# A change to a kernel

A Trainium2 kernel in raw Bass. Each change is traced through the code before it is run; then its result is given, and at the end why.

## The inputs

From the reference program:

~~~python
kernel_name = 'mk_flamingo_gated_d1_seqx_r4_26d503'
~~~

The reference program's inputs, by name, type and shape:

~~~text
x: float32 [4, 512, 512]
ctx_1024: float32 [4, 512, 256]
g_xattn: float32 [1]
g_ffn: float32 [1]
L0_xattn_in_proj_w: float32 [512, 256]
L0_xattn_conv_w: float32 [512, 4]
L0_xattn_conv_b: float32 [512]
L0_xattn_x_proj_w: float32 [48, 512]
L0_xattn_dt_proj_w: float32 [512, 16]
L0_xattn_dt_proj_b: float32 [512]
L0_xattn_A_log: float32 [512, 16]
L0_xattn_D: float32 [512]
L0_ffn_gate_weight: float32 [64, 512]
L0_ffn_inv_mapping: int32 [8, 8]
L0_ffn_mask_up_W: float32 [8, 512, 8]
L0_ffn_gate_W: float32 [8, 352, 512]
L0_ffn_gate_qa: float32 [8, 8, 8, 512]
L0_ffn_gate_qb: float32 [8, 8, 352, 8]
L0_ffn_gate_scale: float32 [8, 352]
L0_ffn_up_W: float32 [8, 352, 512]
L0_ffn_up_qa: float32 [8, 8, 8, 512]
L0_ffn_up_qb: float32 [8, 8, 352, 8]
L0_ffn_up_scale: float32 [8, 352]
L0_ffn_down_W: float32 [8, 512, 352]
L0_ffn_down_qa: float32 [8, 8, 8, 352]
L0_ffn_down_qb: float32 [8, 8, 512, 8]
L0_ffn_down_scale: float32 [8, 512]
L0_ffn_sh_gate_W: float32 [704, 512]
L0_ffn_sh_up_W: float32 [704, 512]
L0_ffn_sh_down_W: float32 [512, 704]
~~~

## The kernel

This version passes the check below. Parts that the changes do not touch are left out, as marked.

~~~python
from contextlib import ExitStack
import concourse.bass as bass
from concourse import mybir
F32 = mybir.dt.float32
F32R = mybir.dt.float32r
I32 = mybir.dt.int32
ALU = mybir.AluOpType
ACT = mybir.ActivationFunctionType
AX_X = mybir.AxisListType.X
P = 128
B, L, H = 4, 512, 512
HC = H // P
LC = L // P
DM = 256
NS, DR, TAPS = 16, 16, 4
NF, NK, NR = 8, 8, 8
# ... lines 17 to 19 left out
I = 352
# ... lines 21 to 28 left out
PRE_IN, PRE_XP, PRE_DT, PRE_ALL = 0, 2 * H, 3 * H, 4 * H
# ... lines 30 to 32 left out
C_ID, C_MA, C_MB, C_E, C_AL, C_CW, C_CB, C_DB, C_D, C_GW, C_GX, C_GF, C_IO, C_ALL = (
    0, 128, 129, 130, 162, 226, 242, 246, 250, 254, 510, 511, 512, 513)
def gated_ssm_moe(nc, x, ctxT, gu, dd, pre, rr, cst, inv, out):
    with ExitStack() as ctx:
        def sb(name, shape, dt=F32):
            return ctx.enter_context(nc.sbuf_tensor(name, shape, dt))
# ... lines 39 to 42 left out
        NB = NX * B
# ... lines 44 to 57 left out
        tile_of = {"gm0": gm[0], "gm1": gm[1], "gm2": gm[2], "dw": dwt, "dq": dqt, "qa": qat, "qb": qbn}
        width = {"gm0": PW[0], "gm1": PW[1], "gm2": PW[2], "dw": RAW, "dq": Q_D, "qa": HC * P, "qb": I}
        raw = [sb("raw%d" % k, [P, RAW]) for k in range(2)]
        with nc.sbuf_tensor("pr", [P, 2, PRE_ALL], F32R) as pr:
            pass
        raw += [sb("raw%d" % k, [P, RAW]) for k in (2, 3)]
        sb("pr_rest", [P, 2 * PRE_ALL - 2 * RAW])
        scr = {k: dram("scr_" + k, [NX if k[0] == "g" or k == "dw" else NF, P, 2 * width[k]]) for k in tile_of}
        scr_pr = dram("scr_pr", [P, 2 * PRE_ALL])
        scr_gq = dram("scr_gq", [NF, P, GQ])
        w_d = dram("w_d", [B, NE, L])
        ws_d = dram("ws_d", [NE, NR, L])
        bc_d = dram("bc_d", [B, NS, 2, L])
        cs = sb("cs", [P, C_GW + 3])
        pm = sb("pm", [NE, NE])
        a_neg = cs[:, C_AL:C_AL + HC * NS]
        cwh, cbh = sb("cwh", [P, HC * TAPS]), sb("cbh", [P, HC])
        gwx = sb("gwx", [P, HC, 3 * NE], F32R)
        sel2 = sb("sel2", [P, NE])
# ... lines 77 to 82 stand in the diff
        aw, dawf = sb("aw", [P, L]), sb("dawf", [P, L])
        inv_f = dawf[0:NE, 0:NE]
        awt, aw_h = sb("awt", [P, 4, L], F32R), sb("aw_h", [P, L], F32R)
        a_g, a_u, aw_g, aw_u = awt[:, 0], awt[:, 1], awt[:, 2], awt[:, 3]
        wsm = sb("wsm", [P, L], F32R)
        daw_s = sb("daw_s", [P, L], F32R)
        tt = sb("tt", [P, 2, L])
        muT = tt[:].rearrange("p a l -> p (a l)")[:, 0:HC * 3 * HALF].rearrange("p (c n) -> p c n", c=HC)
        hhl = sb("hhl", [P, 2, IC, L], F32R)
        hh, hl = hhl[:, 0], hhl[:, 1]
        delta, du = sb("delta", [P, HC, L]), sb("du", [P, HC, L])[:]
        yx = sb("yx", [P, HC, L + TAPS - 1])
# ... lines 95 to 103 stand in the diff
        sc = sb("sc", [P, LC, NE + 2])
        m8 = sb("m8", [P, LC, 8])
# ... lines 106 to 110 left out
        flat = ring[:, 2, 0:LC * NE].rearrange("p (g k) -> p g k", k=NK)
        fz = ring[:, 2, LC * NE:2 * LC * NE].rearrange("p (g k) -> p g k", k=NK)
        soft2 = wr[:, 1].rearrange("p (c a n) -> p c a n", c=LC, a=2)
        wdT = ring[0:NE, 2]
        wT = aw[0:NE, :]
        ss = wsm[:]
        ctx_raw = ring[:, 0:2]
        hold = [dqt[:].rearrange("p a n -> p (a n)")[:, m * L:(m + 1) * L] for m in range(HC - 1)]
        hold.append(qbx[:].rearrange("p a n -> p (a n)")[:, 0:L])
        ctx_h, ctx_l = hold[0:2], hold[2:4]
        u_h, u_l = [a_g, a_u, daw_s[:], aw_g], hold
        s_r, s_st = ring[:, 3].bitcast(F32R), a_g
        gw = ring[:, 3, 0:HC * NE].rearrange("p (c n) -> p c n", c=HC)
        inv_i = ring[0:NE, 3, HC * NE:HC * NE + NE].bitcast(I32)
# ... lines 125 to 131 left out
        xflat = xx[1][:].rearrange("p c l -> p (c l)")
        pre_raw = rep.rearrange("p n a l -> p (n a l)")[:, 0:PRE_ALL]
        rflat, gflat = rep.rearrange("p n a l -> p (n a l)"), ring.rearrange("p n l -> p (n l)")
        raw_0 = [
            ("gm0", 1, rflat[:, 0:1024], -1, -1, -1, -1), ("gm1", 1, rflat[:, 1024:2048], -1, -1, -1, -1),
            ("gm2", 1, rflat[:, 2048:2816], -1, -1, -1, -1), ("dw", 1, gflat[:, 0:1536], -1, -1, -1, -1),
            ("gm0", 2, xflat[:, 0:1024], -1, -1, 5, 6), ("gm1", 2, xflat[:, 1024:2048], -1, -1, 9, 10),
            ("gm2", 2, xflat[:, 0:768], 4, -1, 13, 14), ("qa", 2, xflat[:, 1536:2048], 5, -1, 16, 17),
# ... lines 140 to 146 stand in the diff
        b_q, b_g0, b_u0, b_g1, b_u1, b_d, b_a0, b_a1 = [bank("b_" + n) for n in
                                                        ("q", "g0", "u0", "g1", "u1", "d", "a0", "a1")]
        bg, bu = [b_g0, b_g1, b_g0], [b_u0, b_u1, b_u0]
        ba = [b_a0, b_a1]
        four = [b_g0, b_u0, b_g1, b_u1]
        b_yt = [b_a0, b_a1, b_d, b_q]
        ident = cs[:, C_ID:C_ID + P]
# ... lines 154 to 167 left out
        act_s0, pool_s0, pool_sc0, dma_pst, dma_prl = (
            sem(n) for n in ("act_s0", "pool_s0", "pool_sc0", "dma_pst", "dma_prl"))
        dma_rep = [sem("dma_rep%d" % k) for k in range(NREP)]
        dma_t = {k: sem("dma_" + k) for k in tile_of}
        dma_st = {k: sem("st_" + k) for k in tile_of}
        set_dve, set_act, act_gw = (sem(n) for n in ("set_dve", "set_act", "act_gw"))
# ... lines 174 to 183 left out
        act_da, pool_dbu, dve_scan, dve_p, pool_y, pe_ys = (
            sem(n) for n in ("act_da", "pool_dbu", "dve_scan", "dve_p", "pool_y", "pe_ys"))
# ... lines 186 to 188 left out
        dve_u, act_u, pool_ul, pe_xd, act_sr, act_bc, dve_s, pe_dt, act_abs, act_relu = (
            sem(n) for n in ("dve_u", "act_u", "pool_ul", "pe_xd", "act_sr", "act_bc", "dve_s", "pe_dt", "act_abs",
                             "act_relu"))
        dve_ul, dve_relu, dve_nx = (sem(n) for n in ("dve_ul", "dve_relu", "dve_nx"))
# ... lines 193 to 202 left out
        def need(eng, s_, v):
            if v > 0:
                eng.wait_ge(s_, v)
        def dt_bank(nb, m):
            return four[m] if nb == 0 else ba[(m + 1) % 2]
# ... lines 208 to 226 left out
        piece, slot_of, use_of, before = {}, [], [], []
# ... lines 228 to 256 left out
        def ready(eng, kind, s):
            if from_scratch(s):
                eng.wait_ge(dma_t[kind], loaded(kind, s))
            elif s == 0:
                eng.wait_ge(pool_s0, place_0[kind, 0] + 1)
            else:
                eng.wait_ge(lo_done[slot_of[piece[kind, s]]], use_of[piece[kind, s]])
# ... lines 264 to 277 left out
        def _(sp):
# ... lines 279 to 287 left out
            def raw_load(k):
                kind, s = in_order[k]
                if before[k] >= 0:
                    sp.wait_ge(lo_done[slot_of[k]], use_of[k] - 1)
                elif slot_of[k] < 2:
                    sp.wait_ge(pe_gp, 2 * NF)
                else:
                    sp.wait_ge(pe_dt, 2 * HC)
                    sp.wait_ge(dma_pst, 16)
                src = raw_of(kind, w_index(s))
                dst = raw[slot_of[k]]
                if kind[0] == "g":
                    dst = dst[:, 0:width[kind]].rearrange("p (a i) -> p a i", a=2 * HC)
                elif kind == "dq":
                    dst = dst[:, 0:D_ALL - D_QA]
                elif kind == "qb":
                    dst = dst[:, 0:2 * I]
                else:
                    dst = dst[:, 0:width[kind]]
                sp.dma_start(dst, src).then_inc(dma_raw[slot_of[k]], 16)
            def raw_load_0(n):
# ... lines 309 to 317 left out
                elif n > 5:
                    sp.wait_ge(pool_s0, gone + 1)
# ... lines 320 to 343 left out
            def store_0(n):
                sp.wait_ge(pool_s0, n + 1)
# ... lines 346 to 368 left out
            def stage(e, j):
                need(sp, pe_gp, 2 * (e - 1) + j + 1)
                sp.dma_start(raw[j][:, 0:HC * I], gu[e][:, j * HC * I:(j + 1) * HC * I]).then_inc(dma_stg[j], 16)
            def stage_mu(e):
                need(sp, pe_mu, e)
                sp.dma_start(stg_mu, rr[e][:, R_MU:R_MU + H]).then_inc(dma_mu, 16)
            def stage_qa(e):
                need(sp, pe_gq, e)
# ... lines 377 to 380 left out
            def gqa_load(s):
                r = rho(s)
                need(sp, pe_qa, r)
# ... lines 384 to 392 left out
            def w_load(s):
                r, b, e = rho(s), s // NX, s % NX - 2
                k = r % 2
                need(sp, dve_dawf, r - 1)
                need(sp, pe_qa, r)
                sp.wait_ge(dma_wst, 64 * (b + 1))
                src = w_d[b][e * NK:(e + 1) * NK, :].unsqueeze(1).broadcast_to([NK, NR, L])
# ... lines 400 to 420 left out
            def load_x(nb):
                if nb > 0:
                    sp.wait_ge(act_d_u, HC * (nb + 1))
                    sp.wait_ge(dve_du, 2 * (nb + 1))
# ... lines 425 to 431 stand in the diff
            def store_out(b):
                for k, tc in enumerate(DONE):
                    sp.wait_ge(dve_dn, LC * (NX * (b + 1) - 1) + k + 1)
                    sp.dma_start(out[b][tc * P:(tc + 1) * P, :], xx[b % 2][:, tc, :]).then_inc(dma_out, 16)
            sp.dma_start(cs[:, 0:C_GW], cst[:, 0:C_GW]).then_inc(dma_cst, 16)
            sp.dma_start(cs[:, C_GW:C_GW + 3], cst[:, C_GX:C_ALL]).then_inc(dma_cst, 16)
            sp.dma_start(gw, cst[:, C_GW:C_GX].rearrange("p (c n) -> p c n", c=HC)).then_inc(dma_cst, 16)
# ... lines 439 to 441 left out
            load_x(0)
            stage_mu(0)
            stage(0, 0)
            stage(0, 1)
# ... lines 446 to 449 left out
            sp.dma_start(ws_d[:, 3:NR, :], ss[0:NE].bitcast(F32).unsqueeze(1).broadcast_to([NE, NR - 3, L])
# ... lines 451 to 453 left out
            for e in range(1, NF):
                stage_mu(e)
                stage(e, 0)
# ... lines 457 to 466 stand in the diff
                if e == 5:
                    raw_load_0(10)
                    raw_load_0(11)
                    store_0(9)
                if e == 7:
# ... lines 472 to 481 stand in the diff
                    raw_load_0(8)
                    store_0(6)
                    store_0(7)
                elif e == 6:
# ... lines 486 to 490 left out
            sp.dma_start(scr_pr, pr[:].bitcast(F32).rearrange("p a n -> p (a n)")).then_inc(dma_pst, 16)
# ... lines 492 to 496 left out
                    stores[0] += 1
            def next_pieces(s, kinds):
# ... lines 499 to 505 stand in the diff
            for s in range(NB):
                b, i = divmod(s, NX)
                if i == 0 and b > 0:
                    store_out(b - 1)
                if s > 0:
                    next_pieces(s, ("dw",))
                if i > 2:
                    next_pieces(s, ("dq",))
                if s == NX - 1:
                    stores_to(len(in_order) - 1)
# ... lines 516 to 527 stand in the diff
                    w_store(b)
                    if b < B - 1:
                        sp.wait_ge(pe_xd, b + 2)
                    w_load(s + 1)
                    aw_load(s + 1)
                    next_pieces(s + 1, ("gm2",))
# ... lines 534 to 539 stand in the diff
                    next_pieces(s + 1, ("qa", "gm0", "gm1", "gm2"))
# ... lines 541 to 546 stand in the diff
                        load_ctx(b + 2)
            store_out(B - 1)
            sp.wait_ge(dma_out, 16 * LC * B)
        @block.tensor
        def _(pe):
            mm = nc.tensor.matmul
            def in_proj(nb, ms):
# ... lines 554 to 556 left out
                for m in ms:
# ... lines 558 to 560 left out
                    for c in range(DM // P):
                        o = PRE_IN + c * H + m * P
                        for w, v in three(pr[:, 0, o:o + P], pr[:, 1, o:o + P], ctx_h[c], ctx_l[c]):
                            i = mm(ba[m % 2][:], w, v, start=(n == 0), stop=(n == 5))
                            n += 1
                    i.then_inc(pe_in, 1)
            def x_proj(nb):
# ... lines 568 to 577 stand in the diff
                        n += 1
                i.then_inc(pe_xd, 1)
            def dt_proj(nb, ms):
                pe.wait_ge(dve_s, nb + 1)
                for m in ms:
                    if m == 1:
                        pe.wait_ge(act_bc, nb + 1)
                    if m >= 2 and nb > 0:
# ... lines 586 to 592 stand in the diff
                    pe.wait_ge(dve_y3, HC * nb + dc + 1)
                    for lc in range(LC):
                        i = nc.tensor.transpose(b_yt[lc][:, dc * P:(dc + 1) * P], du[:, dc, lc * P:(lc + 1) * P], ident)
                        if dc == HC - 1:
                            i.then_inc(pe_yt, 1)
            def xn_transposed_0():
                for k, tc in enumerate((0, 2, 1, 3)):
                    pe.wait_ge(dve_nx if tc >= 2 else act_nx, tc % 2 + 1)
                    for hc in range(HC):
                        i = nc.tensor.transpose(b_yt[hc][:, tc * P:(tc + 1) * P],
                                                delta[:, tc, hc * P:(hc + 1) * P], ident)
                        if k == LC - 1:
                            i.then_inc(pe_xnT, 1)
            def xn_transposed(nb, hcs):
                pe.wait_ge(act_nx, LC * nb + 2)
                for hc in hcs:
                    if hc >= 2:
                        pe.wait_ge(dve_xnl, HC * nb + hc - 1)
                    for tc in range(LC):
                        i = nc.tensor.transpose(ba[hc % 2][:, tc * P:(tc + 1) * P],
                                                delta[:, tc, hc * P:(hc + 1) * P], ident)
                    i.then_inc(pe_xnT, 1)
            def logits_T(b):
                if b > 0:
                    pe.wait_ge(dve_dn, LC * NX * b)
                else:
                    pe.wait_ge(act_gw, 3)
                n = 0
                for c in range(HC):
                    for w, v in ((gwx[:, c, 0:2 * NE], xn_h[:, c]), (gwx[:, c, NE:3 * NE], xn_l[:, c])):
                        i = mm(b_q[:], w, v, start=(n == 0), stop=(n == 2 * HC - 1))
                        n += 1
                i.then_inc(pe_lgT, 1)
            def logits(b):
                pe.wait_ge(act_lgT, b + 1)
                for tc in range(LC):
                    i = mm(b_q[:, tc * NE:(tc + 1) * NE], lgT[:, tc * P:(tc + 1) * P], sel2[:], start=True, stop=True)
                i.then_inc(pe_lg, 1)
            def weights_transposed(b):
                pe.wait_ge(dve_rt, ROUTE_STEPS * (b + 1))
                for tc in range(LC):
                    i = mm(b_q[0:NE, tc * P:(tc + 1) * P], wd[:, tc, :], ident, start=True, stop=True)
                i.then_inc(pe_wdT, 1)
            def places(b):
                pe.wait_ge(act_wdT, b + 1)
                for tc in range(LC):
                    i = mm(b_q[:, tc * NE:(tc + 1) * NE], wdT[:, tc * P:(tc + 1) * P], pm[:], start=True, stop=True)
                i.then_inc(pe_fl, 1)
            def soft_transposed(b):
                pe.wait_ge(dve_ft, FLAT_STEPS * (b + 1))
                for tc in range(LC):
                    i = nc.tensor.transpose(b_q[:, tc * P:(tc + 1) * P],
                                            soft2[:, tc, :, :].rearrange("p a k -> p (a k)"), ident)
                i.then_inc(pe_sT, 1)
            def mask_T(e):
                pe.wait_ge(dma_mu, 16 * (e + 1))
                need(pe, dve_gq, e)
                for c in range(HC):
                    i = nc.tensor.transpose(b_d[:, c * P:(c + 1) * P], stg_mu[:, c * P:(c + 1) * P], ident)
                i.then_inc(pe_mu, 1)
            def mask_products(e, k):
                if k == 0:
                    pe.wait_ge(act_mu, e + 1)
                if k == 4:
                    pe.wait_ge(dma_mq, 16 * (e + 1))
                    for c in range(HC):
                        i = mm(b_d[:, I:GQ], muT[:, c, 0:P], stg_qa[:, c * P:(c + 1) * P],
                               start=(c == 0), stop=(c == HC - 1), skip_group_check=True)
                    i.then_inc(pe_gq, 1)
                    return
                j = k // 2
                pe.wait_ge(dma_stg[j], 16 * (e + 1))
                for c in (2 * (k % 2), 2 * (k % 2) + 1):
                    cols = slice(0, P) if j == 0 else slice(HALF, 3 * HALF)
                    i = mm(b_d[:, 0:I], muT[:, c, cols], raw[j][:, c * I:(c + 1) * I],
                           start=(j == 0 and c == 0), stop=(j == 1 and c == HC - 1), skip_group_check=True)
                if k % 2:
                    i.then_inc(pe_gp, 1)
# ... lines 671 to 727 left out
            def qa_mask(s):
# ... lines 729 to 731 left out
                mm(b_q[:], gqa[:], wsm[:], start=False, stop=True).then_inc(pe_qa, 1)
# ... lines 733 to 772 left out
            def adapter_b(s, tc):
                t = slice(tc * P, (tc + 1) * P)
                mm(down_bank(s, tc)[:], daw_s[:, t], dqt[:, 0, QA:Q_D], start=False, stop=True).then_inc(pe_dn, 1)
# ... lines 776 to 867 left out
                    down(s, tc, (2,))
                    adapter_b(s, tc)
# ... lines 870 to 893 stand in the diff
            for b in range(B):
                more = b < B - 1
# ... lines 896 to 900 left out
        def _(act):
            def f(out_, in_, func, **k):
                return nc.scalar.activation(out_, in_, func, **k)
            def rounded(out_, in_):
                return f(out_, in_, ACT.Copy)
            def hi(kind, s):
                k = piece[kind, s]
# ... lines 908 to 911 left out
                need(act, dma_st[kind], stored(kind) * stored_before(kind, s))
                rounded(tile_of[kind][:, 0], raw[slot_of[k]][:, 0:width[kind]]).then_inc(act_hi[slot_of[k]], 1)
            def hi_0(n):
# ... lines 915 to 918 left out
                if n >= 4 and (kind[0] == "g" or kind == "dw"):
                    act.wait_ge(dma_st[kind], stored(kind) * (1 if s == 2 else 2))
                rounded(tile_of[kind][:, 0], src[:, 0:width[kind]]).then_inc(act_s0, 1)
            def exp_tile(nb, T):
                t = 64 * nb + T
                need(act, dve_scan, t - 1)
# ... lines 925 to 928 left out
            def rep_load(nb, n):
                N = NS * nb + n
                need(act, pool_dbu, 4 * (N - NREP + 1))
                need(act, act_c, N - NREP + 1)
                if N < NREP:
                    act.wait_ge(pool_s0, 3)
                act.wait_ge(dma_bc, 32 * (nb + 1))
                act.dma_start(rep[:, N % NREP], bc_d[nb][n].partition_broadcast(P)).then_inc(dma_rep[N % NREP], 16)
            def c_copy(nb, n):
                N = NS * nb + n
                act.wait_ge(dma_rep[N % NREP], 16 * (N // NREP + 1))
                need(act, dve_p, 4 * N)
                if n == 0 and nb > 0:
                    act.wait_ge(dve_dn, LC * (NX * (nb - 1) + 2))
                f(c_bank(nb)[:], rep[:, N % NREP, 1], ACT.Copy).then_inc(act_c, 1)
# ... lines 944 to 951 left out
            def round_ctx(nb):
                act.wait_ge(dma_ctx, 16 * (nb + 1))
                if nb > 0:
                    need(act, pe_dn, LC * NX * (nb - 1))
# ... lines 956 to 959 left out
            def in_evac(nb, ms):
                need(act, dve_y3, HC * nb)
# ... lines 962 to 966 left out
            def conv_tanh(nb, ms):
                act.wait_ge(pe_in, HC * (nb + 1))
                for m in ms:
                    act.wait_ge(dve_cv, 12 * nb + 6 * (m // 2) + 4 + m % 2 + 1)
                    f(du[:, m, :], delta[:, m, :], ACT.Tanh).then_inc(act_tc, 1)
            def u_hi(nb, ms):
                for m in ms:
                    act.wait_ge(dve_u, HC * nb + m + 1)
                    rounded(u_h[m], u_of(nb)[:, m, :]).then_inc(act_u, 1)
            def state_rows(nb):
                act.wait_ge(pe_xd, nb + 1)
                rounded(s_r, ba[0][:]).then_inc(act_sr, 1)
                f(bcs, ba[0][0:HALF, :], ACT.Copy).then_inc(act_bc, 1)
                act.wait_ge(act_bc, nb + 1)
                for k in range(2):
                    act.dma_start(bc_d[nb][:, k, :], bcs[DR + k * NS:DR + (k + 1) * NS, :]).then_inc(dma_bc, 16)
            def dt_evac(nb, ms):
                for m in ms:
                    act.wait_ge(pe_dt, HC * nb + m + 1)
                    bias = cs[:, C_DB + m:C_DB + m + 1]
                    f(du[:, m, :], dt_bank(nb, m)[:], ACT.Abs, bias=bias).then_inc(act_abs, 1)
                    if nb > 0:
                        f(delta[:, m, :], dt_bank(nb, m)[:], ACT.Relu, bias=bias).then_inc(act_relu, 1)
            def exp_abs(nb):
                for q in range(2):
                    act.wait_ge(act_abs, HC * nb + 2 * (q + 1))
                    f(du[:, half[q], :], du[:, half[q], :], ACT.Exp, scale=-1.0).then_inc(act_ev, 1)
            def log_w(nb):
                for q in range(2):
                    act.wait_ge(dve_w, 8 * nb + q + 1)
                    f(y[:, half[q], :], w_e[q], ACT.Ln).then_inc(act_ln, 1)
            def d_u(nb, ms):
                for m in ms:
                    act.wait_ge(dve_w, 8 * nb + 5 + m // 2 if nb > 0 else 4 + 3 * (m // 2))
                    f(y[:, m, :], u_of(nb)[:, m, :], ACT.Copy, scale=cs[:, C_D + m:C_D + m + 1]).then_inc(act_d_u, 1)
            def root(u):
                act.wait_ge(dve_st, STAT_STEPS * u + 5)
                f(st[:, 1, :], st[:, 0, :], ACT.Sqrt).then_inc(act_sqrt, 1)
# ... lines 1005 to 1010 left out
            def tanh_z(nb, c):
                act.wait_ge(act_zn, LC * nb + c + 1)
                act.wait_ge(dma_bc, 32 * (nb + 1))
                need(act, dve_z, LC * nb + c)
                need(act, dve_daw, NF * (nb - 1) + (4 if c < 2 else 5))
                f(zt[:], z[:, c], ACT.Tanh).then_inc(act_tz, 1)
# ... lines 1017 to 1021 left out
            def xn_hi(nb, hcs):
                need(act, pe_gu, IC * NX * nb)
# ... lines 1024 to 1044 left out
            def mu_copy(e):
                act.wait_ge(pe_mu, e + 1)
                need(act, pe_gq, e)
                f(muT[:, :, HALF:P].rearrange("p c (k r) -> p c k r", r=NR)[:, :, :, 0:3],
                  b_d[:].rearrange("p (c a r) -> p c a r", c=HC, r=NR)[:, :, 0:NK, 0:3], ACT.Copy).then_inc(act_mu, 1)
            def gq_round(e):
                act.wait_ge(pe_gq, e + 1)
                need(act, dma_gqs, 16 * (e - 1))
                rounded(gq_st[e % 2], b_d[:, 0:GQ]).then_inc(act_gq, 1)
            def tanh(s, m):
# ... lines 1055 to 1057 left out
                f(tt[0:w, m % 2, :], bg[m][0:w, :], ACT.Tanh, scale=0.5).then_inc(act_tanh, 1)
# ... lines 1059 to 1069 left out
            def place_hi(s):
                if s >= NX:
                    act.wait_ge(pe_gu, IC * s)
                    act.wait_ge(act_aw, rho(s) + 1)
                    for rows, g_ in ((slice(0, HALF), 0), (slice(HALF, P), 1)):
                        act.dma_start(awt[rows, g_:4:2].bitcast(F32),
                                      aw_h[rows].bitcast(F32).unsqueeze(1).broadcast_to([HALF, 2, L])).then_inc(dma_awt, 16)
# ... lines 1077 to 1133 left out
            def routed(b, e):
# ... lines 1135 to 1142 left out
                if split_here:
                    hi("dw", s)
# ... lines 1145 to 1149 left out
                if more and e == 0:
                    log_w(nb)
# ... lines 1152 to 1156 left out
                if more and e == 3:
                    root(2 * nb)
# ... lines 1159 to 1176 left out
                if more and e == NF - 1:
                    root(2 * nb + 1)
# ... lines 1179 to 1199 left out
            f(a_neg, cs[:, C_AL:C_AL + HC * NS], ACT.Exp).then_inc(set_act, 1)
            f(tgx[:], cs[:, C_GW:C_GW + 1], ACT.Tanh).then_inc(set_act, 1)
            round_ctx(0)
            act.wait_ge(dma_pre, 16)
            rounded(pr[:, 0, 0:PRE_XP], pre_raw[:, 0:PRE_XP]).then_inc(act_pre, 1)
            rounded(pr[:, 0, PRE_XP:PRE_ALL], pre_raw[:, PRE_XP:PRE_ALL]).then_inc(act_pre, 1)
            act.wait_ge(set_dve, SETUP_DVE)
# ... lines 1207 to 1243 stand in the diff
                if T in (8, 12, 16, 20):
                    tanh_z(0, (T - 8) // 4)
            root(1)
            norm_x1(0, (0, 1))
            xn_hi(0, range(HC))
            for b in range(B):
                shared_0(b, b < B - 1)
                shared_1(b, b < B - 1)
# ... lines 1252 to 1254 left out
        def _(pool):
# ... lines 1256 to 1258 left out
            def lo_piece(kind, s):
                k = piece[kind, s]
# ... lines 1261 to 1265 left out
            def lo_0(n, part):
# ... lines 1267 to 1272 left out
                if part == parts_0(n) - 1:
                    i.then_inc(pool_s0, 1)
            def scale_0(n):
# ... lines 1276 to 1279 left out
                v.tensor_tensor(q, q, s_, ALU.mult).then_inc(pool_sc0, 1)
            def scale(kind, s):
                k = piece[kind, s]
# ... lines 1283 to 1285 left out
                v.tensor_tensor(q, q, s_, ALU.mult).then_inc(pool_scale, 1)
# ... lines 1287 to 1290 left out
            def u_lo(nb, ms):
                for m in ms:
                    pool.wait_ge(act_u, HC * nb + m + 1)
                    lo(u_l[m], u_of(nb)[:, m, :], u_h[m]).then_inc(pool_ul, 1)
            def dbu(nb, T):
                t, N = 64 * nb + T, NS * nb + T // 4
                if T == 0 or T == 2:
                    pool.wait_ge(dve_du, 2 * nb + T // 2 + 1)
# ... lines 1299 to 1308 stand in the diff
                pool.wait_ge(dve_p, 64 * nb + T + 1)
                if T >= 4:
                    pool.wait_ge(pool_y, 64 * (nb - 1) + T - 3)
                yd = y[:, T % 4, :]
                v.tensor_tensor(yd, yd, ring[:, T % NRING], ALU.add).then_inc(pool_y, 1)
            ctx_lo(0)
# ... lines 1315 to 1327 stand in the diff
                    if T == raw_0[n][4]:
                        scale_0(n)
# ... lines 1330 to 1336 left out
            for b in range(B - 1):
                nb = b + 1
                ctx_lo(nb)
                u_lo(nb, range(HC))
# ... lines 1341 to 1369 left out
        def _(dve):
# ... lines 1371 to 1384 left out
            def lo_piece(kind, s):
                k = piece[kind, s]
                t = tile_of[kind]
                dve.wait_ge(act_hi[slot_of[k]], use_of[k])
# ... lines 1389 to 1400 stand in the diff
            def steps(nb, Ts):
                for T in Ts:
# ... lines 1403 to 1413 left out
            def scales(u, half_):
# ... lines 1415 to 1417 left out
                step(tt_(st[:, 3, :], st[:, 0, :], st[:, 2, :], ALU.mult))
                step(tt_(st[:, 4, :], st[:, 1, :], st[:, 3, :], ALU.add))
                step(v.reciprocal(st[:, 5, :], st[:, 4, :]))
                step(v.tensor_scalar(st[:, 6, :], st[:, 5, :], 1.0 if half_ else 2.0, None, ALU.mult))
                step(stt(st[:, 7, :], mv[:, :, 0], -1.0, st[:, 6, :], ALU.mult, ALU.mult))
            def conv(nb, pair):
                for j in range(TAPS - 1):
                    k = TAPS - 2 - j
                    for m in (2 * pair, 2 * pair + 1):
                        w = cwh[:, m * TAPS + k:m * TAPS + k + 1]
                        src = yx[:, m, k:k + L]
                        if j == 0:
                            dve.wait_ge(act_cv, HC * nb + m + 1)
                        else:
                            dve.wait_ge(dve_cv, 12 * nb + 6 * pair + 2 * (j - 1) + m % 2 + 1)
                        stt(delta[:, m, :], src, w, delta[:, m, :], ALU.mult, ALU.add).then_inc(dve_cv, 1)
            def make_u(nb, ms):
                if nb >= 2:
                    dve.wait_ge(dma_out, 16 * LC * (nb - 1))
                for m in ms:
                    dve.wait_ge(act_tc, HC * nb + m + 1)
                    stt(u_of(nb)[:, m, :], du[:, m, :], 1.0, delta[:, m, :], ALU.add, ALU.mult).then_inc(dve_u, 1)
            def lo_state(nb):
                dve.wait_ge(act_bc, nb + 1)
                stt(s_st, s_r.bitcast(F32), mlo[:], ba[0][:], ALU.mult, ALU.add).then_inc(dve_s, 1)
            def one_plus(nb):
                for q in range(2):
                    dve.wait_ge(act_ev, 2 * nb + q + 1)
                    v.tensor_scalar(w_e[q], du[:, half[q], :], 1.0, None, ALU.add).then_inc(dve_w, 1)
            def rest_of_w(nb):
                for q in range(2):
                    dve.wait_ge(act_ln, 2 * nb + q + 1)
                    stt(w_e[q], w_e[q], 1.0, du[:, half[q], :], ALU.subtract, ALU.subtract).then_inc(dve_w, 1)
# ... lines 1451 to 1458 left out
            def delta_u(nb):
                dve.wait_ge(dve_w, 8 * nb + 8)
                tt_(du, delta[:], u_of(nb)[:], ALU.mult).then_inc(dve_du, 2)
            def u_lo_0(ms):
                for m in ms:
                    dve.wait_ge(act_u, m + 1)
                    lo(u_l[m], u_of(0)[:, m, :], u_h[m]).then_inc(dve_ul, 1)
# ... lines 1466 to 1470 left out
            def softplus_0(q):
                dve.wait_ge(act_ln, q + 1)
                stt(w_e[q], w_e[q], 1.0, du[:, half[q], :], ALU.subtract, ALU.subtract).then_inc(dve_w, 1)
# ... lines 1474 to 1479 left out
                tt_(du[:, half[q], :], delta[:, half[q], :], u_of(0)[:, half[q], :], ALU.mult).then_inc(dve_du, 1)
# ... lines 1481 to 1485 left out
            def gate_z(nb, c):
                dve.wait_ge(act_tz, LC * nb + c + 1)
                stt(z[:, c], zt[:], 1.0, z[:, c], ALU.add, ALU.mult).then_inc(dve_z, 1)
            def gated(nb):
# ... lines 1490 to 1492 left out
                for dc in range(HC):
                    if nb == 0:
                        dve.wait_ge(pe_ys, 61 + dc)
                    src = four[dc][:] if nb == 0 else y[:, dc, :]
                    tt_(du[:, dc, :], src, z[:, dc], ALU.mult).then_inc(dve_y3, 1)
            def add_ssm(nb):
                for lc in range(LC):
                    dve.wait_ge(pe_yt, LC * nb + lc + 1)
                    xt = xx[nb % 2][:, lc, :]
                    stt(xt, b_yt[lc][:], tgx[:], xt, ALU.mult, ALU.add).then_inc(dve_x1, 1)
# ... lines 1503 to 1544 left out
            def soft_lo(b):
                dve.wait_ge(act_wT, b + 1)
                stt(ss, ss.bitcast(F32), mlo[:], b_q[:], ALU.mult, ALU.add).then_inc(dve_ss, 1)
            def hidden(s, m, mid=()):
# ... lines 1549 to 1551 left out
                stt(t, t, 1.0, bg[m][0:w, :], ALU.add, ALU.mult).then_inc(dve_g2, 1)
                dve.wait_ge(dve_g2, IC * s + m + 1)
                stt(t, t, 0.5, bu[m][0:w, :], ALU.mult, ALU.mult).then_inc(dve_h, 1)
# ... lines 1555 to 1558 left out
            def add_down(s, ks=range(LC)):
# ... lines 1560 to 1562 left out
                for k in ks:
# ... lines 1564 to 1567 left out
                    stt(xt, down_bank(s, tc)[:], s_, xt, ALU.mult, ALU.add).then_inc(dve_dn, 1)
            def aw_first(s):
# ... lines 1570 to 1573 left out
                tt_(aw[:], b_q[:], wr[:, r % 2], ALU.mult).then_inc(dve_aw, 1)
# ... lines 1575 to 1580 left out
            def daw_first(s):
                r = rho(s)
                dve.wait_ge(pe_a, r + 1)
                tt_(dawf[:], b_g0[:], wr[:, r % 2], ALU.mult).then_inc(dve_dawf, 1)
# ... lines 1585 to 1587 left out
            def gq_split(e):
                dve.wait_ge(act_gq, e + 1)
                g_ = gq_st[e % 2]
                stt(g_, g_.bitcast(F32), mr1[:], b_d[:, 0:GQ], ALU.mult, ALU.add).then_inc(dve_gq, 1)
# ... lines 1592 to 1692 left out
            v.tensor_scalar(cwh[:], cs[:, C_CW:C_CW + HC * TAPS], 0.5, None, ALU.mult).then_inc(set_dve, 1)
            v.tensor_scalar(cbh[:], cs[:, C_CB:C_CB + HC], 0.5, None, ALU.mult).then_inc(set_dve, 1)
            v.tensor_copy(inv_f, inv_i).then_inc(set_dve, 1)
            v.tensor_reduce(mr1[:], ident.rearrange("p (a r) -> p a r", r=NR)[:, :, 1], AX_X, ALU.add).then_inc(set_dve, 1)
            v.tensor_reduce(mlo[:], ident[:, HALF:P], AX_X, ALU.add).then_inc(set_dve, 1)
            tt_(sel2[:], ident[:, 0:NE], ident[:, NE:P], ALU.add).then_inc(set_dve, 1)
            dve.wait_ge(set_dve, 10)
            v.tensor_scalar(pm[:], inv_f, cs[0:NE, C_GW + 2:C_GW + 3], None, ALU.is_equal).then_inc(set_dve, 1)
            v.tensor_scalar(mr1[:], mr1[:], -1.0, None, ALU.mult).then_inc(set_dve, 1)
            v.tensor_scalar(mlo[:], mlo[:], -1.0, None, ALU.mult).then_inc(set_dve, 1)
            dve.wait_ge(set_act, 1)
            v.tensor_scalar(a_neg, a_neg, -1.0, None, ALU.mult).then_inc(set_dve, 1)
            dve.wait_ge(act_pre, 1)
            lo(pr[:, 1, 0:PRE_XP], pre_raw[:, 0:PRE_XP], pr[:, 0, 0:PRE_XP]).then_inc(dve_lo_in, 1)
            dve.wait_ge(dma_x, 16)
# ... lines 1708 to 1732 stand in the diff
            gated(0)
            add_ssm(0)
            variances(1)
# ... lines 1736 to 1738 left out
            for b in range(B):
                shared_0(b, b < B - 1)
                shared_1(b, b < B - 1)
# ... lines 1742 to 1744 left out
def kernel(**inputs):
# ... lines 1746 to 1784 left out
    xp[:, 0:DR + 2 * NS] = xp[:, HALF:HALF + DR + 2 * NS] = m["x_proj_w"].T
    dt = np.zeros((P, H), f32)
    dt[0:DR] = dt[HALF:HALF + DR] = m["dt_proj_w"].T
# ... lines 1788 to 1790 left out
    cst = np.concatenate([
        np.eye(P), 1 * (i % NR == 0) - 1 * ((i < HALF) & (i % NR == 1)), (i < HALF) & (i % NR == 1), i % HALF == DR + j,
# ... lines 1793 to 1807 left out
~~~

## The check

Each version is built for the chip and then run in the instruction-level simulator with its race detector on. The run must end, and the outputs must be finite and agree with the reference within bounds. A version can fail by a data race, a semaphore race, a deadlock, NaN or inf, wrong values, a read of memory that it has not written, or a refusal by the build. The simulator fills memory that was never written with NaN and refuses most reads of bytes that still belong to an earlier tile.

## Change 1, to the kernel above

~~~diff
--- before.py
+++ after.py
@@ -77,6 +77,8 @@
         mr1, mlo = sb("mr1", [P, 1]), sb("mlo", [P, 1])
         tgx, tgf = sb("tgx", [P, 1]), sb("tgf", [P, 1])
         xx = [sb("xx%d" % k, [P, LC, H]) for k in range(2)]
+        with nc.sbuf_tensor("ring_0", [P, 2 * HC, L], F32) as ring_0:
+            pass
         xnb = sb("xnb", [P, 2, HC, L], F32R)
         xn_h, xn_l = xnb[:, 0], xnb[:, 1]
         wr = sb("wr", [P, 2, L])
@@ -95,9 +97,11 @@
         y = yx[:, :, TAPS - 1:]
         z = sb("z", [P, HC, L])[:]
         zt = dawf
-        NREP, NRING = 3, 4
+        NREP, NRING, NRING_0 = 3, 4, 2 * HC
         rep = sb("rep", [P, NREP, 2, L])[:]
         ring = sb("ring", [P, NRING, L])[:]
+        def ring_at(nb, T):
+            return ring_0[:, T % NRING_0] if nb == 0 else ring[:, T % NRING]
         bst, mv = sb("bst", [P, LC, 6]), sb("mv", [P, LC, 2])
         st = sb("st", [P, 8, LC])
         mx = sb("mx", [P, LC])
@@ -140,7 +144,7 @@
             ("dq", 2, xflat[:, 0:1408], 6, 20, 21, 22), ("dw", 2, xflat[:, 0:1536], 8, -1, 28, 29),
             ("qb", 2, xflat[:, 1344:2048], 9, 36, 37, 38), ("gm0", 0, xflat[:, 0:1024], 9, -1, 40, 41),
             ("gm1", 0, xflat[:, 1024:2048], 10, -1, 44, 45), ("gm2", 0, xflat[:, 0:768], 11, -1, 48, 49),
-            ("dw", 0, xflat[:, 512:2048], 13, -1, 55, 57)]
+            ("dw", 0, xflat[:, 512:2048], 13, -1, 63, 62)]
         place_0 = {(k_, s_): n_ for n_, (k_, s_) in enumerate((q_[0], q_[1]) for q_ in raw_0)}
         def bank(name):
             return ctx.enter_context(nc.psum_tensor(name, [P, 512], F32))
@@ -425,7 +429,8 @@
                 sp.dma_start(xx[nb % 2][:], x[nb].rearrange("(c p) h -> p c h", p=P)).then_inc(dma_x, 16)
             def load_ctx(nb):
                 if nb == 1:
-                    sp.wait_ge(pe_ys, 64)
+                    sp.wait_ge(pool_s0, 4)
+                    sp.wait_ge(dve_s, 1)
                 elif nb > 1:
                     sp.wait_ge(pool_y, 64 * (nb - 1))
                 sp.dma_start(ctx_raw, ctxT[nb].rearrange("p (c l) -> p c l", c=DM // P)).then_inc(dma_ctx, 16)
@@ -457,10 +462,10 @@
                 if e == 3:
                     raw_load_0(7)
                     store_0(5)
+                stage(e, 1)
                 if e == 6:
                     raw_load_0(12)
                     store_0(10)
-                stage(e, 1)
                 if e == 4:
                     raw_load_0(9)
                     store_0(8)
@@ -472,10 +477,9 @@
                     raw_load_0(14)
                     store_0(13)
                 stage_qa(e)
-                if e == 1:
+                if e == 2:
                     raw_load_0(4)
                     raw_load_0(5)
-                elif e == 2:
                     raw_load_0(6)
                     store_0(4)
                 elif e == 3:
@@ -499,7 +503,7 @@
                 for kind in kinds:
                     if from_scratch(s):
                         load(kind, s)
-                    else:
+                    elif before[piece[kind, s]] >= 0:
                         k = piece[kind, s]
                         stores_to(before[k])
                         raw_load(k)
@@ -516,12 +520,13 @@
                     sp.dma_start(pr[:].bitcast(F32).rearrange("p a n -> p (a n)"), scr_pr).then_inc(dma_prl, 16)
                 if i == 0 and b == 0:
                     load_ctx(1)
-                if i == 3 and b < B - 1:
-                    load_x(b + 1)
                 if s + 1 == NB:
                     break
                 if i == 0:
                     next_pieces(s + 1, ("gm0", "gm1", "gm2"))
+                    if b == 0:
+                        raw_load(0)
+                        raw_load(1)
                 elif i == 1:
                     gqa_load(s + 1)
                     next_pieces(s + 1, ("qa", "gm0", "gm1"))
@@ -534,6 +539,9 @@
                     gq_load(s + 1)
                     next_pieces(s + 1, ("qb",))
                     next_pieces(s + 1, ("dq",))
+                    if b == 0:
+                        raw_load(2)
+                        raw_load(3)
                 elif i < NX - 1:
                     w_load(s + 1)
                     gqa_load(s + 1)
@@ -541,6 +549,8 @@
                     gq_load(s + 1)
                     next_pieces(s + 1, ("qb",))
                     aw_load(s + 1)
+                    if i == 3 and b < B - 1:
+                        load_x(b + 1)
                 else:
                     next_pieces(s + 1, ("gm0", "gm1", "gm2"))
                     if b + 2 < B:
@@ -568,10 +578,10 @@
                 pe.wait_ge(act_cv, HC * (nb + 1))
                 n = 0
                 for c in range(HC):
-                    if nb == 0 and c > 0:
-                        pe.wait_ge(dve_ul, c)
+                    if nb == 0:
+                        pe.wait_ge(dve_ul, c + 1)
                     else:
-                        pe.wait_ge(pool_ul, max(1, HC * nb - 3 + c + 1))
+                        pe.wait_ge(pool_ul, HC * (nb - 1) + c + 1)
                     o = PRE_XP + c * P
                     for w, v in three(pr[:, 0, o:o + P], pr[:, 1, o:o + P], u_h[c], u_l[c]):
                         i = mm(ba[0][:], w, v, start=(n == 0), stop=(n == 11))
@@ -586,7 +596,7 @@
                         relu_done(pe, nb, m - 1)
                     o = PRE_DT + m * P
                     mm(dt_bank(nb, m)[:], pr[:, 0, o:o + P], s_st, start=True, stop=False)
-                    mm(dt_bank(nb, m)[:], pr[0:DR, 1, o:o + P], s_st[0:DR, :], start=False, stop=True
+                    mm(dt_bank(nb, m)[:], pr[:, 1, o:o + P], s_st, start=False, stop=True
                        ).then_inc(pe_dt, 1)
             def y_transposed(nb):
                 for dc in range(HC):
@@ -870,24 +880,30 @@
             pe.wait_ge(set_dve, SETUP_DVE)
             pe.wait_ge(dve_lo_in, 1)
             in_proj(0, range(HC))
+            mask_T(0)
+            for k in range(2):
+                mask_products(0, k)
             pe.wait_ge(pool_lo_x, 1)
             x_proj(0)
+            mask_products(0, 2)
             dt_proj(0, range(HC))
-            mask_T(0)
+            for k in (3, 4):
+                mask_products(0, k)
+            mask_T(1)
             for k in range(5):
-                mask_products(0, k)
+                mask_products(1, k)
             for T in range(64):
-                e, p = T // 9 + 1, T % 9
-                if e < NF and p == 0:
+                e, p = T // 10 + 2, T % 10
+                if e < NF and p == 2:
                     mask_T(e)
-                if e < NF and 2 <= p < 7:
-                    mask_products(e, p - 2)
+                if e < NF and 4 <= p < 9:
+                    mask_products(e, p - 4)
                 if T < HC:
                     pe.wait_ge(act_d_u, T + 1)
                     pe.wait_ge(dve_relu, HC)
                     mm(four[T][:], ident, y[:, T, :], start=True, stop=False, skip_group_check=True)
                 pe.wait_ge(dve_p, T + 1)
-                mm(four[T % 4][:], ident, ring[:, T % NRING], start=False, stop=(T >= 60),
+                mm(four[T % 4][:], ident, ring_at(0, T), start=False, stop=(T >= 60),
                    skip_group_check=True).then_inc(pe_ys, 1)
             y_transposed(0)
             xn_transposed_0()
@@ -1207,37 +1223,37 @@
             rounded(gwx[:, :, NE:2 * NE], gw).then_inc(act_gw, 1)
             rounded(gwx[:, :, 2 * NE:3 * NE], aw[:, 0:HC * NE].rearrange("p (c n) -> p c n", c=HC)).then_inc(act_gw, 1)
             rounded(ss, aw[:]).then_inc(act_z0, 1)
-            root(0)
-            f(tgf[:], cs[:, C_GW + 1:C_GW + 1 + 1], ACT.Tanh).then_inc(set_act, 1)
             in_evac(0, range(HC))
             conv_tanh(0, (0, 1))
+            mu_copy(0)
             hi_0(0)
             hi_0(1)
             conv_tanh(0, (2, 3))
             u_hi(0, range(HC))
             hi_0(2)
             hi_0(3)
+            root(0)
+            f(tgf[:], cs[:, C_GW + 1:C_GW + 1 + 1], ACT.Tanh).then_inc(set_act, 1)
             state_rows(0)
             dt_evac(0, range(HC))
             exp_abs(0)
+            log_w(0)
+            gq_round(0)
             for n in range(NREP):
                 rep_load(0, n)
-            log_w(0)
-            mu_copy(0)
             d_u(0, (0, 1))
             exp_tile(0, 0)
+            mu_copy(1)
             for T in range(64):
                 exps(0, (T,))
                 if T == 0:
                     d_u(0, (2, 3))
                 if T == 4:
                     norm_z(0)
-                if T % 9 == 2 and T // 9 + 1 < NF:
-                    mu_copy(T // 9 + 1)
-                if T == 1:
-                    gq_round(0)
-                if T % 9 == 0 and T > 0:
-                    gq_round(T // 9)
+                if T % 10 == 1:
+                    gq_round(T // 10 + 1)
+                if T % 10 == 3 and T // 10 + 2 < NF:
+                    mu_copy(T // 10 + 2)
                 for n in range(4, len(raw_0)):
                     if T == raw_0[n][5]:
                         hi_0(n)
@@ -1299,10 +1315,10 @@
                 if T % 4 == 0:
                     pool.wait_ge(dma_rep[N % NREP], 16 * (N // NREP + 1))
                 if nb == 0:
-                    need(pool, pe_ys, T - NRING + 1)
+                    need(pool, pe_ys, T - NRING_0 + 1)
                 elif T >= NRING:
                     pool.wait_ge(pool_y, 64 * (nb - 1) + T - NRING + 1)
-                v.tensor_tensor(ring[:, T % NRING], du[:, T % 4, :], rep[:, N % NREP, 0], ALU.mult).then_inc(pool_dbu, 1)
+                v.tensor_tensor(ring_at(nb, T), du[:, T % 4, :], rep[:, N % NREP, 0], ALU.mult).then_inc(pool_dbu, 1)
             def add_y(nb, T):
                 if T == 0:
                     pool.wait_ge(act_d_u, HC * (nb + 1))
@@ -1315,13 +1331,13 @@
             pool.wait_ge(act_pre, 2)
             o = slice(PRE_XP, PRE_ALL)
             lo(pr[:, 1, o], pre_raw[:, o], pr[:, 0, o]).then_inc(pool_lo_x, 1)
-            u_lo(0, (0,))
+            pool.wait_ge(dve_ul, HC)
             for n in range(4):
                 lo_0(n, 0)
             pool.wait_ge(pool_s0, 4)
             dbu(0, 0)
             dbu(0, 1)
-            for T in range(64):
+            for T in range(65):
                 if T + 2 < 64:
                     dbu(0, T + 2)
                 for n in range(4, len(raw_0)):
@@ -1389,12 +1405,12 @@
                 lo(t[:, 1], raw[slot_of[k]][:, 0:width[kind]], t[:, 0]).then_inc(lo_done[slot_of[k]], 1)
             def scan(nb, T):
                 t = 64 * nb + T
-                w = ring[:, T % NRING]
+                w = ring_at(nb, T)
                 dve.wait_ge(act_da, t + 1)
                 dve.wait_ge(pool_dbu, t + 1)
                 v.tensor_tensor_scan(w, ba[T % 2][:], w, 0.0, ALU.mult, ALU.add).then_inc(dve_scan, 1)
             def c_mult(nb, T):
-                w = ring[:, T % NRING]
+                w = ring_at(nb, T)
                 dve.wait_ge(dve_scan, 64 * nb + T + 1)
                 dve.wait_ge(act_c, NS * nb + T // 4 + 1)
                 tt_(w, w, c_bank(nb)[:], ALU.mult).then_inc(dve_p, 1)
@@ -1708,25 +1724,24 @@
             for c in range(LC):
                 row_sums(0, xx[0], c)
             variances(0)
+            conv(0, 0)
+            conv(0, 1)
+            make_u(0, range(HC))
+            u_lo_0(range(HC))
             dve.wait_ge(act_gw, 1)
             lo(gwx[:, :, 0:NE], gw, gwx[:, :, NE:2 * NE]).then_inc(act_gw, 1)
             scales(0, True)
-            conv(0, 0)
-            conv(0, 1)
-            make_u(0, range(HC))
-            u_lo_0((1, 2, 3))
             dve.wait_ge(set_act, 3)
             lo_state(0)
             relu_0()
             one_plus(0)
             softplus_0(0)
+            gq_split(0)
             softplus_0(1)
             for T in range(64):
                 steps(0, (T,))
-                if T == 1:
-                    gq_split(0)
-                if T % 9 == 0 and T > 0:
-                    gq_split(T // 9)
+                if T % 10 == 1:
+                    gq_split(T // 10 + 1)
                 if T in (10, 14, 18, 22):
                     gate_z(0, (T - 10) // 4)
             c_mult(0, 63)
~~~

### Trace

1. Hunks in order.
   - ring_0, [P, 8, 512] F32, is opened and closed just before xnb.
   - ring_at(nb, T) picks ring_0 for nb 0 and ring otherwise.
   - raw_0 entry 14 ("dw", 0) moves its hi/lo trips from 55/57 to 63/62.
   - load_ctx(1) waits on pool_s0 4 and dve_s 1 instead of pe_ys 64.
   - SP moves stage(e, 1) and the raw_load_0(4..6) calls. It skips first-use pieces in next_pieces, issues raw_load(0..3) by hand, and moves load_x.
   - x_proj waits on dve_ul c+1 for nb 0.
   - The second dt_proj matmul takes all 128 rows.
   - PE moves mask work for e = 0 to around x_proj and dt_proj and that for e = 1 ahead of the T loop, which now has a period of 10.
   - ACT moves root(0), tgf, mu_copy and gq_round.
   - Pool drops u_lo(0, (0,)), waits dve_ul HC and loops 65 times.
   - DVE moves conv, make_u and u_lo_0 ahead of the gwx low part and scales(0), and gq_split is moved.

2. ring_0 against xnb. ring_0 takes 8*512*4 = 16384 bytes per partition. xnb takes 2*4*512*4 = 16384, so the two coincide and there is no growth. Are there NaN or ordering troubles? Pool dbu writes slot T % 8 before scan reads it. At T = 0 there is no wait, at T = 8 pe_ys 1, and at T = 63 pe_ys 56, which is the last reader of slot 7 (T = 55). The scan and c_mult keep their pool_dbu and dve_scan waits. xn_hi(0) on ACT comes after root(1); its own waits are partly left out, but it rounds results of xn_transposed_0, which PE issues after all 64 pe_ys matmuls. The printed lines raise no conflict.

3. dt_proj operands. pr[:, 1, o:o+P] and s_st are both 128-row F32R, so the shapes are legal. mlo is -1 on rows 64 to 127, so s_st holds the rounded state on the low half and its remainder on the high half. `dt[0:DR] = dt[HALF:HALF + DR]` over a zeroed array means the added rows contribute W_lo times s_lo, or zero. This is a small gain in accuracy.

4. Mask pipeline. PE does e = 0 around x_proj and dt_proj, then e = 1, then e = T//10 + 2: e = 2 at T = 2 to 8, e = 4 at T = 22 to 28, e = 7 at T = 52 to 58. ACT does gq_round(0), mu_copy(1), then gq_round(1) at T = 1, mu_copy(2) at T = 3, and gq_round(7) at T = 61. DVE does gq_split(0) before softplus_0(1) and split 7 at T = 61. Is there a cycle at mask_T(1)? It waits dve_gq 1, which needs act_gq 1, which needs pe_gq 1 from mask_products(0, 4), issued earlier on PE. log_w(0) ahead of gq_round(0) needs only one_plus, which follows relu_0 and dt_proj. No cycle appears.

5. Entry 14. Pool reaches lo at T = 62 and ACT does hi at T = 63. dbu(0, T + 2) ends at T = 61, so every scan input is issued before Pool blocks on the hi. The width of 1536 suggests three parts on trips 62, 63 and 64, which range(65) covers; parts_0 is left out.

6. load_ctx(1) writes ring[:, 0:2]. Entry 3 of raw_0 sits in gflat[:, 0:1536], that is ring slots 0 to 2, and pool_s0 4 closes its lo read, which itself follows its hi. Scans of batch 0 have left ring for ring_0. dve_s 1 says the s_r read is over. That hunk closes.

7. u_lo on DVE. u_lo_0(range(HC)) yields dve_ul 1 to 4, and x_proj waits c + 1 = 1, 2, 3, 4. For nb = 1 the new formula gives pool_ul 1 to 4, matching a Pool count that now starts at nb 1. At nb = 3 it gives 9 to 12, also matching. u_l[0..3] are the hold slices in dqt and qbx. Pool waits dve_ul 4 before lo_0.

8. The DVE reorder, same hunk family. `lo(gwx[:, :, 0:NE], gw, gwx[:, :, NE:2 * NE])` used to stand before conv, make_u and u_lo_0. It now stands after u_lo_0. What does it read? `gw = ring[:, 3, 0:HC * NE]`: 256 columns of ring slot 3, on all partitions. Who writes that slot next? `s_r, s_st = ring[:, 3].bitcast(F32R), a_g`, and ACT's state_rows(0) does `rounded(s_r, ba[0][:])` over all 512 columns. The bytes overlap in columns 0 to 255.

9. Is the ACT write held behind the DVE read? state_rows waits only `act.wait_ge(pe_xd, nb + 1)`. pe_xd 1 comes from the last matmul of x_proj(0). That function waits act_cv 4 and dve_ul 1 to 4, and PE ahead of it waited set_dve, dve_lo_in, mask operands and pool_lo_x. The newest DVE event in that chain is the fourth dve_ul increment, by u_lo_0(3). The gwx lo comes after it in the DVE queue, so the chain says nothing about it. Before the change the lo stood ahead of u_lo_0, and dve_ul 4 on the strict-FIFO Vector queue put it behind state_rows' wait.

10. Could another wait on ACT close it? The lo increments act_gw to 3. Printed waits for act_gw 3 are only in logits_T(0), long after. root(0) now stands before state_rows, but it waits dve_st 5, and variances(0) supplies the operand it roots, ahead of conv. If instead five needed scales(0), scales would be waiting on the root itself, so that reading is impossible. tgf waits for nothing. mu_copy(0) waits pe_mu. hi_0(0..3) has left-out lines, but its sources are rep and ring slots 0 to 2, whose loads have no need of the gwx low part. in_evac and conv_tanh follow dve_cv, which is earlier. u_hi waits dve_u, earlier too.

11. Does DVE's own order help? scales, `set_act` 3 and lo_state come after the lo, and lo_state waits act_bc, which follows the write; this orders later reads only. The engines are independent processors without a semaphore between them, as the Trainium skill's big-picture page states. In time the lo is likely to run first, since PE still has the c = 3 matmuls to do, so values may come out right. The order is luck, not a wait, and a race detector looks for the wait.

12. SP hand-issued loads. raw_load(0) and (1) wait pe_gp 16, reached at e = 7, T = 58 region. raw_load(2) and (3) wait pe_dt 8, from dt_proj(1), whose context was loaded at s = 0. load_x(1) moves past aw_load at i = 3. Parts of the issue order are left out, and the printed lines show no cycle.

13. Weighing. Steps 2 to 7 and 12 close on printed waits or show nothing. Steps 8 to 11 leave a write-after-read pair on ring[:, 3, 0:256], DVE reading gw and ACT writing s_r, unordered on every schedule and met early, before the T loop. The forecast is that the race detector will report a data race there. What remains for a pass is an unseen wait in the left-out hi_0 or SP lines.

Verdict before the run: it fails with a data race (chance of passing: 12 in 100).

### Result

The version failed with a data race.

~~~text
RaceCondition: Single-core race (core 0)
WRITE(ring) without proper synchronization with prior op READ(ring) which is DVE instruction #45, but this WRITE is only synchronized with DVE instructions through #44.
Prior Instruction I-13500 : DVE TensorTensor wait:S[act_gw]>=1 out=[dt.float32r@gwx_set:[[768, 128], [192, 4], [1, 64]]] in=[dt.float32@ring_set+1536:[[2048, 128], [1, 256]], dt.float32@gwx_set+64:[[768, 128], [192, 4], [1, 64]]] op=AluOpType.subtract  update:S[act_gw]++1
Current Instruction I-9313 : ACT Activation wait:S[pe_xd]>=1 out=[dt.float32r@ring_set+1536:[[2048, 128], [1, 512]]] in=[dt.float32@b_a0_set:[[512, 128], [1, 512]], 0, 1, 0] func=ActivationFunctionType.Copy  update:S[act_sr]++1
~~~

## Trying a fix

Steps 8 to 10 found this fault. DVE #45, I-13500, is the moved gwx low part reading `gw`; ACT I-9313 is `rounded(s_r, ba[0][:])`, held by pe_xd 1, which reaches only DVE #44. A wait for act_gw 3 before that write supplies the order and keeps the new DVE sequence.

~~~diff
--- before.py
+++ after.py
@@ -992,4 +992,6 @@
             def state_rows(nb):
                 act.wait_ge(pe_xd, nb + 1)
+                if nb == 0:
+                    act.wait_ge(act_gw, 3)
                 rounded(s_r, ba[0][:]).then_inc(act_sr, 1)
                 f(bcs, ba[0][0:HALF, :], ACT.Copy).then_inc(act_bc, 1)
~~~

act_gw reaches 3 only with both ACT roundings and the DVE subtract, so the write of s_r follows the read. No cycle shows: the subtract needs act_gw 1 and, through u_lo_0, act_u 1 to 4, all issued on ACT before state_rows. The run stopped early, so the remaining risk is a second fault behind this one, in the moved loads, ring_0's alias with xnb, or entry 14, where lines are left out. Chance of passing: 77 in 100.

The patched version passed the check.

The pass confirms that a wait for `act_gw` 3 supplies the missing order, and the check found no second fault behind the first. The patch cures the fault; the patched version was not run on a chip. It gives up only the chance for ACT to write `s_r` before DVE's low-part read is done. The other moved hunks were tested together, so none is proven alone.

## Why change 1 failed

Engines run independently unless a semaphore orders them: the Trainium skill's big-picture page says so and calls unsynchronised access to the same memory a real hazard. Before the change the read of `gw` stood ahead of `u_lo_0((1, 2, 3))`, so `pe.wait_ge(dve_ul, c)` with c = 3 covered it. Whether a chip's timing would let the write overtake the read was not tested.

The trace in hindsight. The forecast was right, and steps 8 and 9 decided it.

One number in step 9 is false: "Before the change the lo stood ahead of u_lo_0, and dve_ul 4" put it behind the wait. The old `u_lo_0((1, 2, 3))` raised `dve_ul` only to 3, and the old `x_proj` waited for at most 3. The protection was as described, with 3 for 4.

Step 10 also says that `in_evac` follows `dve_cv`. In ACT's printed lines only `conv_tanh` waits for it: the one printed wait of `in_evac` is on `dve_y3`, which is no wait for batch 0. The conclusion of the step does not change.

Step 1 counts `raw_load_0(6)` among the moved calls. It stood under `e == 2` before and still does; only `raw_load_0(4)` and `raw_load_0(5)` moved there from `e == 1`. Nothing in the forecast rests on this.

Step 10 rested partly on left-out lines of `hi_0`, and its argument about `root(0)` was inferred from left-out steps. The result settles that doubt, since no wait on ACT covered the read. The pass of the patched version bears out steps 2 to 7 and 12 so far as they found no further fault.

To carry over. When a change moves a read later on one engine's queue, check every later write to the same bytes, under whatever name, by another engine or a DMA. Where the moved read is a compute instruction's, confirm that some wait ahead of that write still counts, directly or through other engines, the read, or a compute instruction or an explicit drain after it on its queue.
